# A change to a kernel

A Trainium2 kernel in raw Bass. Each change is traced through the code before it is run; then its result is given, and at the end why.

## The inputs

From the reference program:

~~~python
kernel_name = 'mk_pixart_seq_d4_seqx_r8_6cc8f3'
~~~

The reference program's inputs, by name, type and shape:

~~~text
x: float32 [32, 100, 128]
cond_1024: float32 [32, 128]
ctx_1024: float32 [32, 1444, 128]
L0_xcond_W_mod: float32 [128, 768]
L0_xcond_b_mod: float32 [768]
L0_xcond_W_qkv: float32 [128, 384]
L0_xcond_b_qkv: float32 [384]
L0_xcond_W_proj: float32 [128, 128]
L0_xcond_b_proj: float32 [128]
L0_xcond_W_qc: float32 [128, 128]
L0_xcond_b_qc: float32 [128]
L0_xcond_W_kvc: float32 [128, 256]
L0_xcond_b_kvc: float32 [256]
L0_xcond_W_cproj: float32 [128, 128]
L0_xcond_b_cproj: float32 [128]
L0_xcond_W_mlp1: float32 [128, 512]
L0_xcond_b_mlp1: float32 [512]
L0_xcond_W_mlp2: float32 [512, 128]
L0_xcond_b_mlp2: float32 [128]
L1_xcond_ln1_g: float32 [128]
L1_xcond_ln1_b: float32 [128]
L1_xcond_aff1_w: float32 [128, 256]
L1_xcond_aff1_b: float32 [256]
L1_xcond_ln2_g: float32 [128]
L1_xcond_ln2_b: float32 [128]
L1_xcond_aff2_w: float32 [128, 256]
L1_xcond_aff2_b: float32 [256]
L1_xcond_sa_qw: float32 [128, 128]
L1_xcond_sa_qb: float32 [128]
L1_xcond_sa_kw: float32 [128, 128]
L1_xcond_sa_kb: float32 [128]
L1_xcond_sa_vw: float32 [128, 128]
L1_xcond_sa_vb: float32 [128]
L1_xcond_sa_ow: float32 [128, 128]
L1_xcond_sa_ob: float32 [128]
L1_xcond_ca_qw: float32 [128, 128]
L1_xcond_ca_qb: float32 [128]
L1_xcond_ca_kw: float32 [128, 128]
L1_xcond_ca_kb: float32 [128]
L1_xcond_ca_vw: float32 [128, 128]
L1_xcond_ca_vb: float32 [128]
L1_xcond_ca_ow: float32 [128, 128]
L1_xcond_ca_ob: float32 [128]
L1_xcond_ffn_w1: float32 [128, 512]
L1_xcond_ffn_b1: float32 [512]
L1_xcond_ffn_w2: float32 [512, 128]
L1_xcond_ffn_b2: float32 [128]
L2_xcond_ln_gamma: float32 [128]
L2_xcond_ln_beta: float32 [128]
L2_xcond_Wq: float32 [128, 128]
L2_xcond_Wk: float32 [128, 128]
L2_xcond_Wv: float32 [128, 128]
L2_xcond_router_W: float32 [384, 3]
L2_xcond_router_b: float32 [3]
L2_xcond_e_w1: float32 [3, 384, 256]
L2_xcond_e_b1: float32 [3, 256]
L2_xcond_e_w2: float32 [3, 256, 128]
L2_xcond_e_b2: float32 [3, 128]
L2_xcond_gate_w1: float32 [384, 128]
L2_xcond_gate_b1: float32 [128]
L2_xcond_gate_w2: float32 [128, 128]
L2_xcond_gate_b2: float32 [128]
L2_xcond_out_w: float32 [128, 128]
L2_xcond_out_b: float32 [128]
L3_xcond_adaln_w: float32 [128, 768]
L3_xcond_adaln_b: float32 [768]
L3_xcond_qkv_w: float32 [128, 384]
L3_xcond_qkv_b: float32 [384]
L3_xcond_sa_proj_w: float32 [128, 128]
L3_xcond_sa_proj_b: float32 [128]
L3_xcond_q_w: float32 [128, 128]
L3_xcond_q_b: float32 [128]
L3_xcond_kv_w: float32 [128, 256]
L3_xcond_kv_b: float32 [256]
L3_xcond_ca_proj_w: float32 [128, 128]
L3_xcond_ca_proj_b: float32 [128]
L3_xcond_fc1_w: float32 [128, 512]
L3_xcond_fc1_b: float32 [512]
L3_xcond_fc2_w: float32 [512, 128]
L3_xcond_fc2_b: float32 [128]
~~~

## The kernel

This version passes the check below. Parts that the changes do not touch are left out, as marked.

~~~python
import concourse.bass as bass
from concourse import mybir
from contextlib import ExitStack
F32 = mybir.dt.float32
BF16 = mybir.dt.bfloat16
ACT = mybir.ActivationFunctionType
ALU = mybir.AluOpType
AX = mybir.AxisListType
P = 128
B = 32
N = 100
S = 1444
T = B * N
HEADS = 16
HD = P // HEADS
CH = 4 * N
# ... lines 17 to 19 left out
PAIRS = HEADS // 2
# ... lines 21 to 26 left out
VW = HD + 1
SCALE = float(HD) ** -0.5
UNROLL = 4
LAG = 3
# ... lines 31 to 34 left out
CROWS = HD * len(SLOT_K)
# ... lines 36 to 39 left out
def wait(eng, sem, value):
    if isinstance(value, int) and value <= 0:
        return
    eng.wait_ge(sem, value)
class Batch:
    def __init__(self, i, off, lag):
        self.i, self.off, self.lag = i, off, lag
        self.b, self.s, self.r = i * lag + off, off % lag, i + off // lag
    def prev(self):
        return Batch(self.i, self.off - 1, self.lag)
def tok(buf, c, n=CH):
    return buf[:, bass.ds(c * n, n)]
def bank(g, c):
    return g.ps[:, bass.ds(c * BANK, CH)]
# ... lines 54 to 65 left out
        for k, (w, src) in enumerate(zip(weights, sources)):
            ins = g.nc.tensor.matmul(bank(g, c), w, src(c), start=(k == 0), stop=(k == len(weights) - 1))
        ins.then_inc(full, 1)
def dve_center(g, dve, src, xc, mean_full, centered):
    for c in chunks(dve):
        dve.wait_ge(mean_full, c + 1)
        g.nc.vector.tensor_tensor(tok(xc, c), tok(src, c), bank(g, c), ALU.subtract).then_inc(centered, 1)
# ... lines 73 to 88 left out
def pool_normalize(g, pool, xc, sq, rstd_ready, normed):
    for c in chunks(pool):
        pool.wait_ge(rstd_ready, c + 1)
        g.nc.gpsimd.tensor_tensor(tok(xc, c), tok(xc, c), tok(sq, c), ALU.mult).then_inc(normed, 1)
def dve_modulate(g, dve, xn, mul, add, normed, modulated):
    for c in chunks(dve):
        dve.wait_ge(normed, c + 1)
        for b in batches_of(c):
            g.nc.vector.tensor_scalar(tok(xn, b, N), tok(xn, b, N), mul[:, bass.ds(b, 1)], add[:, bass.ds(b, 1)],
                                      ALU.mult, ALU.add).then_inc(modulated, 1)
def act_split(g, act, f, parts, f_ready, high, rest, middle):
    for c in chunks(act):
        act.wait_ge(f_ready, c + 1)
        g.nc.scalar.activation(parts[:, 0, bass.ds(c * CH, CH)], tok(f, c), ACT.Copy).then_inc(high, 1)
    for c in chunks(act):
        act.wait_ge(rest, c + 1)
        g.nc.scalar.activation(parts[:, 1, bass.ds(c * CH, CH)], tok(f, c), ACT.Copy).then_inc(middle, 1)
def pool_split(g, pool, f, parts, high, rest, middle, low):
    for c in chunks(pool):
        pool.wait_ge(high, c + 1)
        g.nc.gpsimd.tensor_tensor(tok(f, c), tok(f, c), parts[:, 0, bass.ds(c * CH, CH)],
                                  ALU.subtract).then_inc(rest, 1)
    for c in chunks(pool):
        pool.wait_ge(middle, c + 1)
        g.nc.gpsimd.tensor_tensor(parts[:, 2, bass.ds(c * CH, CH)], tok(f, c),
                                  parts[:, 1, bass.ds(c * CH, CH)], ALU.subtract).then_inc(low, 1)
def sp_parts_out(g, sp, parts, dram, low, stored):
    for c in chunks(sp):
        sp.wait_ge(low, c + 1)
        sp.dma_start(dram[:, :, bass.ds(c * CH, CH)], parts[:, :, bass.ds(c * CH, CH)]).then_inc(stored, 16)
# ... lines 119 to 143 left out
def setup_phase(g, x, cond):
    nc = g.nc
    with ExitStack() as st:
# ... lines 147 to 152 left out
        with nc.Block() as block:
# ... lines 154 to 176 left out
            def _(dve):
# ... lines 178 to 180 left out
                nc.vector.tensor_scalar(g.csilu[:, :], g.csilu[:, :], 0.5, 0.5, ALU.mult, ALU.add).then_inc(ccopied, 1)
                dve.wait_ge(ccopied, 2)
                nc.vector.tensor_tensor(g.csilu[:, :], g.csilu[:, :], g.condT[:, :], ALU.mult).then_inc(ccopied, 1)
# ... lines 184 to 220 left out
def permute_phase(g, sb, weights, biases):
    nc = g.nc
    perm, wq, wk, b2 = sb("perm", [P, P]), sb("perm_wq", [P, P]), sb("perm_wk", [P, P]), sb("perm_b", [P, 2])
    out = lambda t: t[:, :].rearrange("p (e d j) -> p e d j", e=2, d=HD)
    src = lambda w: w.rearrange("p (e j d) -> p e d j", e=2, d=HD)
# ... lines 226 to 242 left out
def l1_mod_phase(g, pairs):
    nc = g.nc
    with ExitStack() as st:
        sem = Sems(g, st)
        done = sem("mod_folded")
        with nc.Block() as block:
            @block.vector
            def _(dve):
                n = 0
                for gamma, beta, ln_g, ln_b in pairs:
                    nc.vector.scalar_tensor_tensor(out=beta, in0=gamma, scalar=ln_b, in1=beta,
                                                   op0=ALU.mult, op1=ALU.add).then_inc(done, 1)
                    n += 1
                    dve.wait_ge(done, n)
                    nc.vector.tensor_scalar(gamma, gamma, ln_g, None, ALU.mult).then_inc(done, 1)
                    n += 1
def project_phase(g, src, xn, eps, mod, projections, residual=None, norm=True, attn=None):
    nc = g.nc
    with ExitStack() as st:
# ... lines 262 to 282 left out
        with nc.Block() as block:
# ... lines 284 to 296 left out
            def _(dve):
# ... lines 298 to 305 left out
                for i, (w, bias, dram, scale) in enumerate(projections):
                    for c in chunks(dve):
# ... lines 308 to 310 left out
                        nc.vector.tensor_scalar(tok(sq, c), bank(g, c), bias, scale, ALU.add,
                                                ALU.mult).then_inc(f_ready[i], 1)
# ... lines 313 to 342 left out
def pe_attention_close(g, pe, attn, A):
    pe_linear(g, pe, [attn["w"]], [lambda c: tok(g.oT, c)], A.o_ready, 1, None, A.full)
def dve_attention_close(g, dve, attn, A):
    nc = g.nc
    for c in chunks(dve):
        nc.vector.reciprocal(tok(g.den, c), tok(g.den, c)).then_inc(A.recip, 1)
# ... lines 349 to 353 left out
    else:
        for c in chunks(dve):
            dve.wait_ge(A.bank_read, c + 1)
            for b in batches_of(c):
                nc.vector.scalar_tensor_tensor(out=tok(g.xT, b, N), in0=tok(g.den, b, N),
                                               scalar=attn["gate"][:, bass.ds(b, 1)], in1=tok(g.xT, b, N),
                                               op0=ALU.mult, op1=ALU.add).then_inc(A.gated, 1)
def pool_attention_close(g, pool, A):
    for c in chunks(pool):
        pool.wait_ge(A.recip, c + 1)
        g.nc.gpsimd.tensor_tensor(tok(g.oT, c), tok(g.oT, c), tok(g.den, c), ALU.mult).then_inc(A.divided, 1)
def act_attention_close(g, act, attn, A):
    for c in chunks(act):
        act.wait_ge(A.divided, c + 1)
        g.nc.scalar.activation(tok(g.oT, c), tok(g.oT, c), ACT.Identity, bias=attn["vb"]).then_inc(A.o_ready, 1)
    if attn["gate"] is None:
        return
    for c in chunks(act):
        act.wait_ge(A.full, c + 1)
        g.nc.scalar.activation(tok(g.den, c), bank(g, c), ACT.Identity, bias=attn["b"]).then_inc(A.bank_read, 1)
def mlp_phase(g, attn, eps, mod, w1, b1, w2, b2, gelu, gate):
    nc = g.nc
    with ExitStack() as st:
# ... lines 377 to 380 left out
        hidden = [g.oT, g.den, sq, h2]
# ... lines 382 to 388 left out
        with nc.Block() as block:
# ... lines 390 to 401 left out
            def _(dve):
# ... lines 403 to 411 left out
                                                       in1=tok(g.xT, c), op0=ALU.add, op1=ALU.add).then_inc(x_done, 1)
                else:
                    for c in chunks(dve):
                        dve.wait_ge(y_read, c + 1)
                        for b in batches_of(c):
                            nc.vector.scalar_tensor_tensor(out=tok(g.xT, b, N), in0=tok(xn, b, N),
                                                           scalar=gate[:, bass.ds(b, 1)], in1=tok(g.xT, b, N),
                                                           op0=ALU.mult, op1=ALU.add).then_inc(x_done, 1)
            @block.gpsimd
            def _(pool):
                pool_attention_close(g, pool, A)
                pool_normalize(g, pool, xn, sq, rstd_ready, normed)
            @block.scalar
            def _(act):
                act_attention_close(g, act, attn, A)
                act_square(g, act, xn, sq, centered, squared)
                act_std(g, act, sq, var_read, std_ready)
                for m in range(4):
                    for c in chunks(act):
                        act.wait_ge(h_full[m], c + 1)
                        if m == 0:
                            act.wait_ge(modulated, B)
                        nc.scalar.activation(tok(hidden[m], c), bank(g, c), gelu,
                                             bias=b1[:, m:m + 1]).then_inc(h_ready[m], 1)
                if gate is not None:
                    for c in chunks(act):
                        act.wait_ge(y_full, c + 1)
                        nc.scalar.activation(tok(xn, c), bank(g, c), ACT.Identity, bias=b2).then_inc(y_read, 1)
def self_attention_phase(g, wv, xn):
    nc, ps = g.nc, g.ps
# ... lines 442 to 448 stand in the diff
    with ExitStack() as st:
        sem = Sems(g, st)
        sb = lambda name, shape, dt=F32: st.enter_context(nc.sbuf_tensor(f"{name}_{g.serial}", shape, dt))
        qextra = sb("qextra", [ROWS, PAIRS, 2 * CH], BF16)
        queries = [g.kst[1], g.kst[2], qextra]
        keys = g.kst[0]
        vals = [sb(f"vals{s}", [N, GB, HEADS, VW]) for s in range(LAG)]
        xb = [sb(f"xb{s}", [P, CH]) for s in range(LAG)]
# ... lines 457 to 475 stand in the diff
            ins.then_inc(v_full, 1)
        def pe_max(k, t):
            b, s, r = k.b, k.s, k.r
# ... lines 479 to 485 stand in the diff
            for i in range(4):
                h = 4 * (t % 4) + i
                o = M_BANK + BANK * (t % 2) + N * i
                q0, k0 = CH * (h % 2) + N * bb, CH * s + N * bb
                ins = nc.tensor.matmul(ps[0:N, o:o + N], queries[s][0:SROWS, h // 2, q0:q0 + N],
# ... lines 491 to 497 stand in the diff
        def pe_scores(k, n):
            b, s, r = k.b, k.s, k.r
            bb, hf = n // 2, n % 2
            if n == 0:
                wait(g.pe, neg_loaded[s], 16 * MROWS * (r + 1))
            else:
                wait(g.pe, exp_done, H * b + n - 1)
            k0 = CH * s + N * bb
            for jj in range(4):
                o = ST_BANK + (2 * hf + jj // 2) * BANK + 2 * N * (jj % 2)
                both = queries[s][0:ROWS, 4 * hf + jj, 0:2 * CH].rearrange("p (e n) -> p e n", e=2)[:, :, N * bb:N * bb + N]
                ins = nc.tensor.matmul(ps[0:N, o:o + 2 * N].rearrange("p (e n) -> p e n", e=2),
                                       keys[0:ROWS, 4 * hf + jj, k0:k0 + N], both, start=True, stop=True)
            ins.then_inc(st_full, 1)
        def pe_values(k, n):
            b, s, r = k.b, k.s, k.r
            bb, hf = n // 2, n % 2
            if hf == 0:
                wait(g.pe, o_read, GB * b + bb - 1)
            if n == 0:
                wait(g.pe, v_read, b + 1)
            wait(g.pe, exp_done, H * b + n + 1)
            for i in range(8):
                h = 8 * hf + i
                q = 32 * (h % 4)
                o = O_BANKS[bb % 2] + N * (h // 4)
                ins = nc.tensor.matmul(ps[q:q + VW, o:o + N], vals[s][:, bb, h, :], probs[hf][0:N, N * i:N * i + N],
                                       start=(hf == 0 and i < 4), stop=True, skip_group_check=True)
            ins.then_inc(pv_done, 1)
        def pe_group(k3, k2=None):
            done = 0
            for n in range(H):
                pe_scores(k3, n)
                if k2 is not None:
                    for t in range(done, tiles_by(n)):
                        pe_max(k2, t)
                    done = tiles_by(n)
                if n:
                    pe_values(k3, n - 1)
                if k2 is not None and n == TURN_M:
                    pe_turn_max(k2)
                    pe_tokens_values(k2)
            pe_values(k3, H - 1)
        def act_values(k):
            wait(g.act, v_full, k.b + 1)
            nc.scalar.activation(vals[k.s][:, :, :, 0:HD],
# ... lines 544 to 549 stand in the diff
                wait(g.act, pv_done, H * k3.b + max(n - 1, 0))
                src = ps[0:N, (2 * hf) * BANK:(2 * hf + 2) * BANK].rearrange("p (k n) -> p k n", k=2)[:, :, 0:CH]
# ... lines 552 to 557 stand in the diff
            nc.vector.tensor_reduce(maxima[:, t // 4, c:c + 4], ps[0:N, at:at + CH].rearrange("p (h k) -> p h k", h=4),
# ... lines 559 to 579 stand in the diff
            if k3 is None:
                for t in range(MT):
                    dve_max(k2, t)
                dve_negmax(k2)
                return
            done = 0
            for n in range(H):
                if k2 is not None:
                    for t in range(done, tiles_by(n)):
                        dve_max(k2, t)
                    done = tiles_by(n)
                if n % 2 == 0 and n:
                    dve_out(k3, n // 2 - 1)
                if k2 is not None and n == TURN_M:
                    dve_negmax(k2)
            dve_out(k3, GB - 1)
        def pool_tokens(k):
            wait(g.pool, v_full, k.b - LAG + 1)
            nc.gpsimd.tensor_tensor(xb[k.s][:, :], tok(xn, k.b), g.zero[:, 0:1].to_broadcast([P, CH]), ALU.add).then_inc(tokens_ready, 1)
        def sp_stacks(k):
            b, s, r, sp = k.b, k.s, k.r, g.sp
            wait(sp, st_full, H * (b - LAG + 1))
            for slot, part in enumerate(Q_PARTS):
                for e in range(2):
                    src = g.qscr[:, part, bass.ds(b * CH, CH)].rearrange("(j q) n -> q j n", q=16)[8 * e:8 * e + 8]
                    at = 16 * slot + 8 * e
                    sp.dma_start(queries[s][at:at + 8, :, CH * e:CH * e + CH], src).then_inc(q_loaded[s], 16)
            for slot, part in enumerate(K_PARTS):
                src = g.kall[:, part, bass.ds(b * CH, CH)].rearrange("(j q) n -> q j n", q=16)
                sp.dma_start(keys[16 * slot:16 * slot + 16, :, CH * s:CH * s + CH], src).then_inc(k_loaded[s], 16)
        def sp_negmax(k):
            s, sp = k.s, g.sp
            wait(sp, neg_steps, 4 * k.b + 4)
            for e in range(2):
# ... lines 614 to 635 stand in the diff
        with nc.Block() as block:
            @block.tensor
            def _(pe):
                g.pe = pe
                pe.wait_ge(set_up, SET_UP)
                for t in range(MT):
                    pe_max(known(0), t)
                pe_turn_max(known(0))
                pe_tokens_values(known(0))
                pe_group(known(0), known(1))
                for i in range(loops):
                    for u in range(1, LAG + 1):
                        pe_group(at(i, u), at(i, u + 1))
                pe_group(known(G - 1))
            @block.scalar
            def _(act):
                g.act = act
                act.wait_ge(set_up, SET_UP)
                act_values(known(0))
                act_group(known(0), known(1))
                for i in range(loops):
# ... lines 657 to 662 stand in the diff
                nc.vector.memset(qextra[:, :, :], 0.0).then_inc(cleared, 1)
                for o in O_BANKS:
                    nc.vector.memset(ps[:, o:o + CH], 0.0).then_inc(set_up, 1)
                for s in range(LAG):
                    nc.vector.memset(vals[s][:, :, :, HD:VW], 1.0).then_inc(set_up, 1)
                dve_group(None, known(0))
                dve_group(known(0), known(1))
                for i in range(loops):
                    for u in range(1, LAG + 1):
                        dve_group(at(i, u), at(i, u + 1))
                dve_group(known(G - 1))
            @block.gpsimd
            def _(pool):
                g.pool = pool
                for b in range(LAG):
                    pool_tokens(known(b))
                for b in range(LAG, G):
                    pool_tokens(known(b))
            @block.sync
            def _(sp):
                g.sp = sp
                sp_stacks(known(0))
                sp_stacks(known(1))
                sp_negmax(known(0))
                sp.wait_ge(cleared, 1)
                for b in range(G):
                    if b == 1:
                        for i in range(loops - 1):
                            for u in range(1, LAG + 1):
                                sp_group(at(i, u), at(i, u + 1), at(i, u + 2))
# ... lines 693 to 699 stand in the diff
        self.b = i * lag + u
    def k(self, ahead):
        u = self.u + ahead
        if not self.looped and not 0 <= u < B:
            return None
        return Batch(self.i, u, self.lag)
def ring_tables(kt_tiles, skips):
    place, at = {}, 0
    order = []
    for kt, tiles in enumerate(kt_tiles):
        for tile in tiles:
            if tile in skips:
                at += 1
            place[tile] = at
            order.append(tile)
            at += 1
    assert at % 3 == 0
    older = {}
    for tile in order:
        same = [t for t in order if place[t] % 3 == place[tile] % 3]
        i = same.index(tile)
        older[tile] = [(t, 0) for t in reversed(same[:i])] + [(t, -1) for t in reversed(same)]
    return place, older
def cross_attention_phase(g, wk, kb, wv, normed):
    nc, ps = g.nc, g.ps
    kts = KTS
    KT = len(kts)
    H2 = 2 * KT
    widths, starts = [482, 482, 480], [0, 482, 964]
    MT = HEADS * 3
# ... lines 730 to 743 left out
    with ExitStack() as st:
        sem = Sems(g, st)
        sb = lambda name, shape, dt=F32: st.enter_context(nc.sbuf_tensor(f"{name}_{g.serial}", shape, dt))
        vals = [sb(f"vals{s}", [P, KT, HEADS, VW]) for s in range(LAG)]
        probs = [[sb(f"probs{i}{hf}", [P, 8 * N]) for hf in range(2)] for i in range(2)]
        spare = sb("spare", [1, 2])
        osb = [sb(f"osb{s}", [P, CH]) for s in range(LAG)]
        maxima = sb("maxima", [N, MT])
        rowmax = sb("rowmax", [N, HEADS])
        nparts = sb("nparts", [HEADS, 3, N], BF16)
# ... lines 754 to 761 left out
        slots = lambda name: [sem(f"{name}{s}") for s in range(LAG)]
        ctx_loaded, ctx_ready = slots("ctx_loaded"), sem("ctx_ready")
# ... lines 764 to 766 left out
        k_written, k_loaded = slots("k_written"), slots("k_loaded")
        qst_loaded, neg_loaded = slots("qstack_loaded"), slots("negmax_loaded")
        m_full, m_read, rowmax_ready, neg_steps = sem("max_full"), sem("max_read"), sem("rowmax_ready"), sem("negmax_steps")
        t_full = sem("turn_full")
        st_full, exp_done, pv_done = sem("scores_full"), sem("exp_done"), sem("pv_done")
        o_read, o_moved = sem("o_read"), slots("o_moved")
# ... lines 773 to 775 left out
        def slot_rows(s, e, first, n):
            return g.kscr[s].rearrange("(e r d) (j n) -> e (d j) r n", e=2, d=HD, j=PAIRS)[e, :, first:first + n]
        def max_tile(slot, x):
            return (slot.k(1), x + MAX_A) if x < MT - MAX_A else (slot.k(2), x - (MT - MAX_A))
        def prep_batch(slot, name):
            return slot.k(2) if name[0] == "V" else slot.k(3)
        def pe_ring_free(slot, tile):
            for t, back in older[tile]:
                if t == "turn":
                    k = slot.k(1 + back)
                    if k is not None:
                        wait(g.pe, neg_steps, 4 * (k.b + 1))
# ... lines 788 to 793 left out
                else:
                    k = slot.k((1 if t < MT - MAX_A else 2) + back)
                    if k is not None:
                        wait(g.pe, m_read, MT * k.b + (t + MAX_A) % MT + 1)
# ... lines 798 to 827 left out
        def pe_max(slot, x):
# ... lines 829 to 832 left out
            if t == 0:
                wait(g.pe, k_loaded[s], 16 * (r + 1))
# ... lines 835 to 841 left out
        def pe_turn_max(slot):
# ... lines 843 to 848 left out
            nc.tensor.transpose(ps[0:HEADS, at:at + N], rowmax[:, :], g.ident[0:N, 0:N]).then_inc(t_full, 1)
        def pe_scores(k, n):
            b, s, r = k.b, k.s, k.r
            kt, hf = n // 2, n % 2
            if n == 0:
                wait(g.pe, neg_loaded[s], 16 * 6 * (r + 1))
# ... lines 855 to 860 left out
        def pe_values(k, kt):
            b, s, r = k.b, k.s, k.r
            if kt == 0:
                wait(g.pe, o_read, b)
                wait(g.pe, p_read, S1 * b + PREP_INDEX["V2"] + 1)
            wait(g.pe, exp_done, H2 * b + 2 * kt + 2)
            for hf in range(2):
                for e in range(2):
                    for jj in range(4):
                        h, q = 8 * e + 4 * hf + jj, 32 * jj
                        o = O_BANK + N * (2 * e + hf)
                        ins = nc.tensor.matmul(ps[q:q + VW, o:o + N], vals[s][:, kt, h, :],
# ... lines 873 to 876 left out
        def pe_slot(slot):
            k, before = slot.k(0), slot.k(-1)
            for kt in range(KT):
# ... lines 880 to 884 left out
                if kt == 0 and before is not None:
                    pe_values(before, KT - 1)
# ... lines 887 to 894 left out
        def act_prep(slot, name):
# ... lines 896 to 912 left out
            else:
# ... lines 914 to 917 left out
                ins = nc.scalar.activation(vals[s][:, k0:k0 + full, :, 0:HD],
                                           ps[:, at:at + 128 * full].rearrange("p (k h d) -> p k h d", k=full, h=HEADS),
                                           ACT.Copy)
                if i == 2:
                    n = kts[-1]
                    ins = nc.scalar.activation(vals[s][0:n, KT - 1, :, 0:HD],
                                               ps[0:n, at + 384:at + 512].rearrange("p (h d) -> p h d", h=HEADS),
# ... lines 925 to 962 left out
        def dve_max(slot, x):
# ... lines 964 to 967 left out
            wait(dve, m_full, MT * k.b + t + 1)
# ... lines 969 to 973 left out
            nc.vector.reduce_max(maxima[:, col:col + 1], ps[0:N, at:at + widths[c]], AX.X).then_inc(m_read, 1)
        def dve_rowmax(k):
            dve = g.dve
            wait(dve, m_read, MT * (k.b + 1))
# ... lines 978 to 980 left out
        def dve_negmax(k):
            b, dve = k.b, g.dve
            at = bank_of("turn")
            top, rest = ps[0:HEADS, at:at + N], ps[0:HEADS, at + N:at + 2 * N]
            p = k.prev()
            wait(dve, t_full, b + 1)
            wait(dve, neg_loaded[p.s], 16 * 6 * (p.r + 1))
            nc.vector.tensor_scalar(nparts[:, 0, :], top, -1.0, None, ALU.mult).then_inc(neg_steps, 1)
            wait(dve, neg_steps, 4 * b + 1)
            nc.vector.scalar_tensor_tensor(out=rest, in0=top, scalar=-1.0, in1=nparts[:, 0, :],
                                           op0=ALU.mult, op1=ALU.subtract).then_inc(neg_steps, 1)
            wait(dve, neg_steps, 4 * b + 2)
            nc.vector.tensor_copy(nparts[:, 1, :], rest).then_inc(neg_steps, 1)
            wait(dve, neg_steps, 4 * b + 3)
            nc.vector.tensor_tensor(nparts[:, 2, :], rest, nparts[:, 1, :], ALU.subtract).then_inc(neg_steps, 1)
        def dve_out(k):
            wait(g.dve, pv_done, KT * (k.b + 1))
            nc.vector.tensor_copy(osb[k.s][:, :], ps[:, O_BANK:O_BANK + CH]).then_inc(o_read, 1)
        def dve_slot(slot):
            before, k1, k4 = slot.k(-1), slot.k(1), slot.k(4)
            for x in range(MT):
                dve_max(slot, x)
                if x == 2 and before is not None:
                    dve_out(before)
                if x == MT - MAX_A - 1 and k1 is not None:
# ... lines 1006 to 1008 left out
                if normed and k4 is not None:
                    if 4 <= x < 4 + KT:
                        dve_stats(k4, x - 4)
                    if x == MT - 8:
                        dve_aggregate(k4)
                    if x == MT - 3:
                        dve_ctx_rstd(k4)
        def pool_copy(out, src):
            return nc.gpsimd.tensor_tensor(out, src, g.zero[0:src.shape[0], 0:1].to_broadcast(list(src.shape)), ALU.add)
        def pool_norm(k):
# ... lines 1019 to 1022 left out
            for step, (column, op) in enumerate(((meanvar[:, :, 0:1], ALU.subtract), (rstd[:, :].unsqueeze(2), ALU.mult))):
                if step:
                    wait(pool, ctx_ready, 4 * b + 2)
                nc.gpsimd.tensor_tensor(ctok[s][:, 0:last, :], ctok[s][:, 0:last, :],
                                        column[:, 0:last, :].to_broadcast([P, last, P]), op).then_inc(ctx_ready, 1)
                nc.gpsimd.tensor_tensor(ctok[s][0:n, last, :], ctok[s][0:n, last, :],
                                        column[0:n, last, :].to_broadcast([n, P]), op).then_inc(ctx_ready, 1)
        def pool_split_keys(k):
# ... lines 1031 to 1033 left out
            p = k.prev()
# ... lines 1035 to 1037 left out
            nc.gpsimd.tensor_tensor(kf[:, :], kf[:, :], parts[:, 0, :], ALU.subtract).then_inc(split, 1)
# ... lines 1039 to 1041 left out
            nc.gpsimd.tensor_tensor(parts[:, 2, :], kf[:, :], parts[:, 1, :], ALU.subtract).then_inc(parts_ready, 1)
        def pool_slot(slot):
            k3, k4 = slot.k(3), slot.k(4)
            if k3 is not None:
                pool_split_keys(k3)
            if normed and k4 is not None:
                pool_norm(k4)
        def sp_load_ctx(k):
# ... lines 1050 to 1053 left out
            sp.dma_start(ctok[s][:, 0:full, :], g.ctx[bass.ds(b, 1), 0:128 * full, :].rearrange("a (k p) c -> p (a k) c", p=P)).then_inc(ctx_loaded[s], 16)
            sp.dma_start(ctok[s][0:kts[-1], full, :], g.ctx[bass.ds(b, 1), 128 * full:S, :].rearrange("a p c -> p (a c)")).then_inc(ctx_loaded[s], 16)
        def sp_stacks(k):
# ... lines 1057 to 1060 left out
            sp.dma_start(g.kst[s][:, :, :].rearrange("p j n -> p (j n)"), g.kscr[s]).then_inc(k_loaded[s], 16)
            for e in range(2):
                for part, (first, copies) in enumerate(Q_SLOTS):
                    for slot in range(first, first + copies):
                        at = QHALF * e + HD * slot
                        sp.dma_start(g.qst[s][at:at + HD, :, N * e:N * e + N],
                                     g.qx[bass.ds(b, 1), e, part].rearrange("a (d j) n -> (a d) j n", j=PAIRS)).then_inc(qst_loaded[s], 16)
        def sp_negmax(k):
            b, s, r = k.b, k.s, k.r
            sp = g.sp
            wait(sp, neg_steps, 4 * b + 4)
            for e in range(2):
                for part in range(3):
                    at = QHALF * e + CROWS + part
                    sp.dma_start(g.qst[s][at:at + 1, :, N * e:N * e + N], nparts[8 * e:8 * e + 8, part, :]).then_inc(neg_loaded[s], 16)
# ... lines 1076 to 1082 left out
        def sp_out(k):
            b, s, r = k.b, k.s, k.r
            sp = g.sp
            wait(sp, o_read, b + 1)
            sp.dma_start(g.oscr[s], osb[s][:, :]).then_inc(o_moved[s], 16)
            wait(sp, o_moved[s], 144 * r + 16)
            src = g.oscr[s].rearrange("(c r) (a n) -> a c r n", r=32, n=N)
            for a in range(4):
                sp.dma_start(g.oT[32 * a:32 * a + 32, bass.ds(b * N, N)], src[a, :, 0:HD, :]).then_inc(o_moved[s], 16)
                sp.dma_start(g.den[32 * a:32 * a + 32, bass.ds(b * N, N)],
                             src[a, :, HD:HD + 1, :].to_broadcast([4, HD, N])).then_inc(o_moved[s], 16)
        def sp_slot(slot):
# ... lines 1095 to 1098 left out
            if slot.k(-1) is not None:
                sp_out(slot.k(-1))
# ... lines 1101 to 1105 left out
        known = lambda b: Slot(0, b, LAG, False)
        looped = lambda i, u: Slot(i, u, LAG, True)
        first = known(0).k(0)
        with nc.Block() as block:
# ... lines 1110 to 1135 left out
            def _(dve):
                g.dve = dve
                nc.vector.memset(ps[:, O_BANK:O_BANK + CH], 0.0).then_inc(ones, 1)
                for s in range(LAG):
                    nc.vector.memset(vals[s][:, KT - 1, :, :], 0.0).then_inc(zeros, 1)
                    nc.vector.memset(vals[s][:, 0:KT - 1, :, HD:VW], 1.0).then_inc(ones, 1)
                    dve.wait_ge(zeros, s + 1)
                    nc.vector.memset(vals[s][0:kts[-1], KT - 1, :, HD:VW], 1.0).then_inc(ones, 1)
# ... lines 1144 to 1175 left out
            def _(sp):
# ... lines 1177 to 1194 left out
                sp_out(known(B - 1).k(0))
                for s in range(LAG):
                    sp.wait_ge(o_moved[s], 144 * len(range(s, B, LAG)))
def l2_query_phase(g, nx, u, gamma, beta, eps, wq, wkT):
    nc = g.nc
    with ExitStack() as st:
# ... lines 1201 to 1206 left out
        with nc.Block() as block:
# ... lines 1208 to 1214 left out
            def _(dve):
# ... lines 1216 to 1218 left out
                for c in chunks(dve):
                    dve.wait_ge(normed, c + 1)
                    nc.vector.tensor_scalar(tok(nx, c), tok(nx, c), gamma, beta, ALU.mult, ALU.add).then_inc(affine, 1)
# ... lines 1222 to 1234 left out
def l2_attention_phase(g, u):
    nc, ps = g.nc, g.ps
# ... lines 1237 to 1239 left out
    with ExitStack() as st:
        sem = Sems(g, st)
        sb = lambda name, shape, dt=F32: st.enter_context(nc.sbuf_tensor(f"{name}_{g.serial}", shape, dt))
# ... lines 1243 to 1253 left out
        def sp_load(sp, k):
            b, s, r = k.b, k.s, k.r
            wait(sp, e_full, b - LAG + 1)
            sp.dma_start(ctok[s][:, 0:full, :], g.ctx[bass.ds(b, 1), 0:128 * full, :].rearrange("a (k p) c -> p (a k) c", p=P)).then_inc(ctx_loaded[s], 16)
            sp.dma_start(ctok[s][0:kts[-1], full, :], g.ctx[bass.ds(b, 1), 128 * full:S, :].rearrange("a p c -> p (a c)")).then_inc(ctx_loaded[s], 16)
# ... lines 1259 to 1305 left out
        def dve_scores(dve, k):
# ... lines 1307 to 1311 left out
            nc.vector.tensor_scalar(nmx[s][:, :], mx[s][:, :], -1.0, None, ALU.mult).then_inc(nmx_done, 1)
        def dve_normalize_weights(dve, k):
# ... lines 1314 to 1317 left out
            nc.vector.tensor_scalar(pq[s][:, :], pq[s][:, :], inv[s][:, 0:1], None, ALU.mult).then_inc(p_norm, 1)
# ... lines 1319 to 1331 left out
        def dve_out(dve, k):
            b, s, r = k.b, k.s, k.r
            wait(dve, e_full, b + 1)
            nc.vector.tensor_copy(g.oT[:, bass.ds(b * N, N)], ps[:, E_BANK:E_BANK + N]).then_inc(e_read, 1)
        def pool_query(pool, k):
            b, s, r = k.b, k.s, k.r
            wait(pool, s_full, b - 1)
            nc.gpsimd.tensor_tensor(ub[s][:, :], u[:, bass.ds(b * N, N)], g.zero[:, 0:1].to_broadcast([P, N]), ALU.add).then_inc(u_ready, 1)
        at = lambda i, off: Batch(i, off, LAG)
        known = lambda b: Batch(0, b, LAG)
# ... lines 1342 to 1401 left out
def l2_experts_phase(g, nx, w):
    nc = g.nc
    E = 3
    with ExitStack() as st:
        sem = Sems(g, st)
        sb = lambda name: st.enter_context(nc.sbuf_tensor(f"{name}_{g.serial}", [P, T], F32))
        probs = [sb(f"router{e}") for e in range(E)]
        top, h0, h1, routed, term = sb("top"), sb("h0"), sb("h1"), sb("routed"), sb("term")
        ev = g.den
        anchor = lambda c: g.condT[:, bass.ds(c * 4, 4)].unsqueeze(2).to_broadcast([P, 4, N])
# ... lines 1412 to 1420 left out
        o_full, o_read, x_done = sem("delta_full"), sem("delta_read"), sem("x_done")
        with nc.Block() as block:
            @block.tensor
            def _(pe):
                pe_linear(g, pe, [w["wv"]], [lambda c: tok(g.oT, c)], None, 1, None, ev_full)
                free = ev_read
                for e in range(E):
                    pe_linear(g, pe, [w["router"][:, k, e:e + 1].to_broadcast([P, P]) for k in range(3)], combined,
# ... lines 1429 to 1465 left out
            def _(dve):
# ... lines 1467 to 1469 left out
                for c in chunks(dve):
                    dve.wait_ge(r_read[1], c + 1)
                    nc.vector.tensor_tensor(tok(top, c), tok(probs[0], c), tok(probs[1], c), ALU.max).then_inc(top1, 1)
                for c in chunks(dve):
                    dve.wait_ge(r_read[2], c + 1)
                    dve.wait_ge(top1, c + 1)
                    nc.vector.tensor_tensor(tok(top, c), tok(top, c), tok(probs[2], c), ALU.max).then_inc(top2, 1)
                for c in chunks(dve):
                    dve.wait_ge(top2, c + 1)
                    for e in range(E):
                        nc.vector.tensor_tensor(tok(probs[e], c), tok(probs[e], c), tok(top, c), ALU.subtract).then_inc(less, 1)
                for c in chunks(dve):
                    dve.wait_ge(exped, E * (c + 1))
                    nc.vector.tensor_tensor(tok(top, c), tok(probs[0], c), tok(probs[1], c), ALU.add).then_inc(sum1, 1)
                for c in chunks(dve):
                    dve.wait_ge(sum1, c + 1)
                    nc.vector.tensor_tensor(tok(top, c), tok(top, c), tok(probs[2], c), ALU.add).then_inc(sum2, 1)
                for c in chunks(dve):
                    dve.wait_ge(sum2, c + 1)
                    nc.vector.reciprocal(tok(top, c), tok(top, c)).then_inc(inv, 1)
                for c in chunks(dve):
                    dve.wait_ge(inv, c + 1)
                    for e in range(E):
                        nc.vector.tensor_tensor(tok(probs[e], c), tok(probs[e], c), tok(top, c), ALU.mult).then_inc(weights, 1)
                for e in range(E):
                    for c in chunks(dve):
# ... lines 1496 to 1499 left out
                        nc.vector.scalar_tensor_tensor(out=tok(routed if e == 0 else term, c), in0=bank(g, c),
                                                       scalar=w["b2"][:, e:e + 1], in1=tok(probs[e], c),
                                                       op0=ALU.add, op1=ALU.mult).then_inc(y_read[e], 1)
                for c in chunks(dve):
                    dve.wait_ge(o_full, c + 1)
                    dve.wait_ge(added[E - 1], c + 1)
                    nc.vector.scalar_tensor_tensor(out=tok(term, c), in0=bank(g, c), scalar=w["ob"], in1=tok(h1, c),
                                                   op0=ALU.add, op1=ALU.mult).then_inc(o_read, 1)
                for c in chunks(dve):
                    dve.wait_ge(o_read, c + 1)
# ... lines 1510 to 1548 left out
def transformer_layer(g, a, pre, names, eps, l1):
    nc = g.nc
    with ExitStack() as st:
        g.serial += 1
        sb = lambda name, shape: st.enter_context(nc.sbuf_tensor(f"{name}_{pre}", shape, F32))
# ... lines 1554 to 1609 left out
def router_layer(g, a):
    nc = g.nc
    get = lambda n: a[f"L2_xcond_{n}"]
    with ExitStack() as st:
        sb = lambda name, shape: st.enter_context(nc.sbuf_tensor(f"{name}_L2", shape, F32))
# ... lines 1615 to 1623 left out
        rb = load("rb", get("router_b").rearrange("(a e) -> a e", a=1).to_broadcast([P, 3]), [P, 3])
        w1 = load("ew1", get("e_w1").rearrange("e (k p) r -> p (e k) r", p=P), [P, 9, 2 * P])
        b1 = load("eb1", get("e_b1").rearrange("e (r p) -> p (e r)", p=P), [P, 6])
        w2 = load("ew2", get("e_w2").rearrange("e (k p) h -> p (e k) h", p=P), [P, 6, P])
        b2 = load("eb2", get("e_b2").rearrange("e p -> p e"), [P, 3])
        g1, gb1 = load("g1", weight(get("gate_w1")), [P, 3, P]), load("gb1", row(get("gate_b1")), [P, 1])
        g2, gb2 = load("g2", get("gate_w2"), [P, P]), load("gb2", row(get("gate_b2")), [P, 1])
        ow, ob = load("ow", get("out_w"), [P, P]), load("ob", row(get("out_b")), [P, 1])
        load_phase(g, loads, [])
        with ExitStack() as s2:
            sem = Sems(g, s2)
            turned, copied = sem("wk_turned"), sem("wk_copied")
            with nc.Block() as block:
                @block.tensor
                def _(pe):
                    nc.tensor.transpose(g.ps[:, 0:P], wk[:, :], g.ident[:, :]).then_inc(turned, 1)
                @block.vector
                def _(dve):
                    dve.wait_ge(turned, 1)
                    nc.vector.tensor_copy(wkT[:, :], g.ps[:, 0:P]).then_inc(copied, 1)
        nx = sb("nx", [P, T])
        l2_query_phase(g, nx, g.den, gamma[:, 0:1], beta[:, 0:1], 1e-5, wq[:, :], wkT[:, :])
        l2_attention_phase(g, g.den)
        l2_experts_phase(g, nx, dict(wv=wv[:, :], router=router, rb=rb, w1=w1[:].rearrange("p (e k) r -> p e k r", e=3),
                                     b1=b1, w2=w2[:].rearrange("p (e k) r -> p e k r", e=3), b2=b2, g1=g1, gb1=gb1[:, 0:1],
                                     g2=g2[:, :], gb2=gb2[:, 0:1], out=ow[:, :], ob=ob[:, 0:1]))
def program(nc, a, out, layers=(0, 1, 2, 3)):
    g = Ctx()
    g.nc, g.serial = nc, 0
    g.ctx = a["ctx_1024"]
    g.qscr = nc.dram_tensor("q_parts", (P, 3, T), BF16).ap()
# ... lines 1655 to 1661 stand in the diff
        g.ps = st.enter_context(nc.psum_tensor("ps", [P, 8 * BANK], F32))
        g.xT, g.oT, g.den = sb("xT", [P, T]), sb("oT", [P, T]), sb("den", [P, T])
        g.ident, g.meaner = sb("ident", [P, P]), sb("meaner", [P, P])
        g.eps6, g.zero = sb("eps6", [P, 1]), sb("zero", [P, 1])
        g.condT, g.csilu = sb("condT", [P, B]), sb("csilu", [P, B])
        setup_phase(g, a["x"], a["cond_1024"])
        n0 = dict(qkv="W_qkv", bqkv="b_qkv", o="W_proj", bo="b_proj", q="W_qc", bq="b_qc", kv="W_kvc", bkv="b_kvc",
                  co="W_cproj", bco="b_cproj", w1="W_mlp1", b1="b_mlp1", w2="W_mlp2", b2="b_mlp2", wmod="W_mod", bmod="b_mod")
        n3 = dict(qkv="qkv_w", bqkv="qkv_b", o="sa_proj_w", bo="sa_proj_b", q="q_w", bq="q_b", kv="kv_w", bkv="kv_b",
                  co="ca_proj_w", bco="ca_proj_b", w1="fc1_w", b1="fc1_b", w2="fc2_w", b2="fc2_b", wmod="adaln_w", bmod="adaln_b")
        if 0 in layers:
            transformer_layer(g, a, "L0", n0, 1e-6, False)
        if 1 in layers:
            transformer_layer(g, a, "L1", {}, 1e-5, True)
        if 2 in layers:
            router_layer(g, a)
        if 3 in layers:
            transformer_layer(g, a, "L3", n3, 1e-6, False)
        output_phase(g, out)
def kernel(**inputs):
    import numpy as _np
    import concourse.bacc as _bacc
    from concourse import mybir as _mybir
    from concourse.bass_utils import run_bass_kernel_spmd as _run
    nc = _bacc.Bacc("TRN2", target_bir_lowering=False, num_devices=1)
    arrays, handles = {}, {}
    for name, value in inputs.items():
        arr = _np.ascontiguousarray(value)
        arrays[f"in_{name}_dram"] = arr
        handles[name] = nc.dram_tensor(f"in_{name}_dram", arr.shape, _mybir.dt.from_np(arr.dtype), kind="ExternalInput").ap()
    out = nc.dram_tensor("out_0_dram", (B, N, P), _mybir.dt.float32, kind="ExternalOutput").ap()
# ... lines 1693 to 1695 left out
~~~

## The check

Each version is built for the chip and then run in the instruction-level simulator with its race detector on. The run must end, and the outputs must be finite and agree with the reference within bounds. A version can fail by a data race, a semaphore race, a deadlock, NaN or inf, wrong values, a read of memory that it has not written, or a refusal by the build. The simulator fills memory that was never written with NaN and refuses most reads of bytes that still belong to an earlier tile.

## Change 1, to the kernel above

~~~diff
--- before.py
+++ after.py
@@ -442,7 +442,8 @@
     GB, G = CH // N, NCH
     H = 2 * GB
     MT = GB * HEADS // 4
-    LAST_M, TURN_M = 5, 5
+    LAST_M, TURN_M = 3, 3
+    OUT_N, BACK_N = 1, 4
     LD = 16 * SLOTS
     ST_BANK, O_BANKS, M_BANK = 0, (4 * BANK, 7 * BANK), 5 * BANK
     V_BANK = M_BANK + BANK
@@ -457,19 +458,19 @@
         probs = [sb(f"probs{s}", [P, 8 * N]) for s in range(2)]
         osb = [sb(f"osb{s}", [P, HEADS // 4, GB, N]) for s in range(LAG)]
         maxima = sb("maxima", [N, GB, HEADS])
-        negmax = sb("negmax", [HEADS, CH])
         nparts = sb("nparts", [HEADS, 3, CH], BF16)
         slots = lambda name: [sem(f"{name}{s}") for s in range(LAG)]
         set_up, cleared, tokens_ready = sem("set_up"), sem("extra_stack_cleared"), sem("tokens_ready")
         v_full, v_read = sem("values_full"), sem("values_read")
-        q_loaded, k_loaded, neg_loaded, o_moved = slots("q_loaded"), slots("k_loaded"), slots("negmax_loaded"), slots("o_moved")
+        q_loaded, k_loaded, neg_loaded = slots("q_loaded"), slots("k_loaded"), slots("negmax_loaded")
+        o_written, o_moved = slots("o_written"), slots("o_moved")
         m_full, m_read, neg_steps = sem("max_full"), sem("max_read"), sem("negmax_steps")
         st_full, exp_done, pv_done, o_read = sem("scores_full"), sem("exp_done"), sem("pv_done"), sem("o_read")
         SET_UP = len(O_BANKS) + LAG
         tiles_by = lambda n: min(MT, -(-MT * (n + 1) // LAST_M))
         def pe_tokens_values(k):
             wait(g.pe, tokens_ready, k.b + 1)
-            wait(g.pe, m_read, (MT + 1) * k.b + MT)
+            wait(g.pe, m_read, MT * (k.b + 1))
             for bb in range(GB):
                 ins = nc.tensor.matmul(ps[0:N, V_BANK + P * bb:V_BANK + P * bb + P], xb[k.s][:, N * bb:N * bb + N],
                                        wv, start=True, stop=True)
@@ -479,7 +480,8 @@
             if t == 0:
                 wait(g.pe, k_loaded[s], LD * (r + 1))
                 wait(g.pe, q_loaded[s], 2 * LD * (r + 1))
-            wait(g.pe, m_read, (MT + 1) * b + max(t - 1, 0))
+                wait(g.pe, neg_steps, 4 * b)
+            wait(g.pe, m_read, MT * b + max(t - 1, 0))
             if t == 1:
                 wait(g.pe, v_read, b)
             bb = t // 4
@@ -491,7 +493,7 @@
                                        keys[0:SROWS, h // 2, k0:k0 + N], start=True, stop=True)
             ins.then_inc(m_full, 1)
         def pe_turn_max(k):
-            wait(g.pe, m_read, (MT + 1) * k.b + MT)
+            wait(g.pe, m_read, MT * (k.b + 1))
             for bb in range(GB):
                 ins = nc.tensor.transpose(ps[0:HEADS, M_BANK + N * bb:M_BANK + N * bb + N], maxima[:, bb, :], g.ident[0:N, 0:N])
             ins.then_inc(m_full, 1)
@@ -544,6 +546,7 @@
                                  ps[0:N, V_BANK:V_BANK + GB * P].rearrange("p (b h d) -> p b h d", b=GB, h=HEADS),
                                  ACT.Copy).then_inc(v_read, 1)
         def act_group(k3, k2=None):
+            before = Batch(0, k3.b - 1, LAG) if k3.b else None
             for n in range(H):
                 hf = n % 2
                 wait(g.act, st_full, H * k3.b + n + 1)
@@ -552,6 +555,10 @@
                 nc.scalar.activation(probs[hf][0:N, :].rearrange("p (k n) -> p k n", k=2), src, ACT.Exp).then_inc(exp_done, 1)
                 if k2 is not None and n == TURN_M + 1:
                     act_values(k2)
+                if before is not None and n == OUT_N:
+                    act_out(before)
+                if before is not None and n == BACK_N:
+                    act_back(before)
         def dve_max(k, t):
             wait(g.dve, m_full, (MT + 1) * k.b + t + 1)
             at, c = M_BANK + BANK * (t % 2), 4 * (t % 4)
@@ -559,21 +566,22 @@
                                     AX.X, ALU.max).then_inc(m_read, 1)
         def dve_negmax(k):
             b, dve = k.b, g.dve
+            top = ps[0:HEADS, M_BANK:M_BANK + CH]
+            p = k.prev()
             wait(dve, m_full, (MT + 1) * (b + 1))
-            wait(dve, neg_steps, 4 * b)
-            nc.vector.tensor_scalar(negmax[:, :], ps[0:HEADS, M_BANK:M_BANK + CH], -1.0, None, ALU.mult).then_inc(m_read, 1)
-            wait(dve, m_read, (MT + 1) * (b + 1))
-            p = k.prev()
             wait(dve, neg_loaded[p.s], 16 * MROWS * (p.r + 1))
-            nc.vector.tensor_copy(nparts[:, 0, :], negmax[:, :]).then_inc(neg_steps, 1)
+            nc.vector.tensor_scalar(nparts[:, 0, :], top, -1.0, None, ALU.mult).then_inc(neg_steps, 1)
             wait(dve, neg_steps, 4 * b + 1)
-            nc.vector.tensor_tensor(negmax[:, :], negmax[:, :], nparts[:, 0, :], ALU.subtract).then_inc(neg_steps, 1)
+            nc.vector.scalar_tensor_tensor(out=top, in0=top, scalar=-1.0, in1=nparts[:, 0, :],
+                                           op0=ALU.mult, op1=ALU.subtract).then_inc(neg_steps, 1)
             wait(dve, neg_steps, 4 * b + 2)
-            nc.vector.tensor_copy(nparts[:, 1, :], negmax[:, :]).then_inc(neg_steps, 1)
+            nc.vector.tensor_copy(nparts[:, 1, :], top).then_inc(neg_steps, 1)
             wait(dve, neg_steps, 4 * b + 3)
-            nc.vector.tensor_tensor(nparts[:, 2, :], negmax[:, :], nparts[:, 1, :], ALU.subtract).then_inc(neg_steps, 1)
+            nc.vector.tensor_tensor(nparts[:, 2, :], top, nparts[:, 1, :], ALU.subtract).then_inc(neg_steps, 1)
         def dve_out(k, bb):
             wait(g.dve, pv_done, H * k.b + 2 * bb + 2)
+            if bb == 0:
+                wait(g.dve, o_written[k.s], 128 * k.r)
             o = O_BANKS[bb % 2]
             nc.vector.tensor_copy(osb[k.s][:, :, bb, :], ps[:, o:o + CH].rearrange("p (a n) -> p a n", n=N)).then_inc(o_read, 1)
         def dve_group(k3, k2=None):
@@ -614,22 +622,27 @@
                 for part in range(3):
                     at = SROWS + 3 * e + part
                     sp.dma_start(queries[s][at:at + 1, :, CH * e:CH * e + CH], nparts[e:HEADS:2, part, :]).then_inc(neg_loaded[s], 16)
-        def sp_out(k):
-            b, s, r, sp = k.b, k.s, k.r, g.sp
-            wait(sp, o_read, GB * (b + 1))
-            sp.dma_start(g.oself[s], osb[s][:, :, :, :].rearrange("p a b n -> p (a b n)")).then_inc(o_moved[s], 16)
-            wait(sp, o_moved[s], 144 * r + 16)
-            src = g.oself[s].rearrange("(c r) (a n) -> a c r n", r=32, n=CH)
-            for a in range(4):
-                sp.dma_start(g.oT[32 * a:32 * a + 32, bass.ds(b * CH, CH)], src[a, :, 0:HD, :]).then_inc(o_moved[s], 16)
-                sp.dma_start(g.den[32 * a:32 * a + 32, bass.ds(b * CH, CH)],
-                             src[a, :, HD:HD + 1, :].to_broadcast([4, HD, CH])).then_inc(o_moved[s], 16)
+        def act_out(k):
+            b, s, r, act = k.b, k.s, k.r, g.act
+            wait(act, o_read, GB * (b + 1))
+            wait(act, o_moved[s], 32 * r)
+            for c in range(4):
+                q = 32 * c
+                act.dma_start(g.oself[s].rearrange("(a c d) n -> c d a n", c=4, d=HD)[c],
+                              osb[s][q:q + HD, :, :, :].rearrange("p a b n -> p a (b n)")).then_inc(o_written[s], 16)
+                act.dma_start(g.dself[s].rearrange("(a c) n -> c a n", c=4)[c:c + 1],
+                              osb[s][q + HD:q + VW, :, :, :].rearrange("p a b n -> p a (b n)")).then_inc(o_written[s], 16)
+        def act_back(k):
+            b, s, r, act = k.b, k.s, k.r, g.act
+            wait(act, o_written[s], 128 * (r + 1))
+            act.dma_start(g.oT[:, bass.ds(b * CH, CH)], g.oself[s]).then_inc(o_moved[s], 16)
+            act.dma_start(g.den[:, bass.ds(b * CH, CH)],
+                          g.dself[s].unsqueeze(1).to_broadcast([HEADS, HD, CH])).then_inc(o_moved[s], 16)
         def sp_group(k3, k2, k1):
             if k1 is not None:
                 sp_stacks(k1)
             if k2 is not None:
                 sp_negmax(k2)
-            sp_out(k3)
         at = lambda i, off: Batch(i, off, LAG)
         known = lambda b: Batch(0, b, LAG) if b < G else None
         loops = (G - 2) // LAG
@@ -657,6 +670,8 @@
                     for u in range(1, LAG + 1):
                         act_group(at(i, u), at(i, u + 1))
                 act_group(known(G - 1))
+                act_out(known(G - 1))
+                act_back(known(G - 1))
             @block.vector
             def _(dve):
                 g.dve = dve
@@ -693,7 +708,7 @@
                     if not 1 <= b <= LAG * (loops - 1):
                         sp_group(known(b), known(b + 1), known(b + 2))
                 for s in range(LAG):
-                    sp.wait_ge(o_moved[s], 144 * len(range(s, G, LAG)))
+                    sp.wait_ge(o_moved[s], 32 * len(range(s, G, LAG)))
 class Slot:
     def __init__(self, i, u, lag, looped):
         self.i, self.u, self.lag, self.looped = i, u, lag, looped
@@ -1655,7 +1670,8 @@
     g.kall = nc.dram_tensor("k_parts", (P, 3, T), BF16).ap()
     g.qx = nc.dram_tensor("cross_q_parts", (B, 2, PARTS, HALF, N), BF16).ap()
     g.kscr = [nc.dram_tensor(f"ctx_k_stack{s}", (P, PAIRS * S), BF16).ap() for s in range(LAG)]
-    g.oself = [nc.dram_tensor(f"o_self_sums{s}", (P, 4 * CH), F32).ap() for s in range(LAG)]
+    g.oself = [nc.dram_tensor(f"o_self_sums{s}", (P, CH), F32).ap() for s in range(LAG)]
+    g.dself = [nc.dram_tensor(f"o_self_totals{s}", (HEADS, CH), F32).ap() for s in range(LAG)]
     g.oscr = [nc.dram_tensor(f"o_sums{s}", (P, CH), F32).ap() for s in range(LAG)]
     with ExitStack() as st:
         sb = lambda name, shape: st.enter_context(nc.sbuf_tensor(name, shape, F32))
~~~

### Trace

1. Hunks in order.
- Constants: LAST_M and TURN_M go 5 to 3; OUT_N = 1 and BACK_N = 4 are new.
- Buffers and semaphores: `negmax` is removed; `o_written` (three slots) is added.
- `pe_tokens_values`, `pe_max`, `pe_turn_max`: `m_read` now counts MT per batch; `pe_max` at t == 0 also waits `neg_steps, 4 * b`.
- `act_group`: calls `act_out(before)` at n = 1 and `act_back(before)` at n = 4.
- `dve_negmax`: works in PSUM bank 5, with `top` rewritten in place.
- `dve_out`: waits `o_written[k.s], 128 * k.r` at bb == 0.
- `sp_out` is replaced by `act_out` and `act_back` on the ScalarE queue, through `oself` (P, CH) and `dself` (HEADS, CH).
- ACT tail and SP tail waits: 32 per batch instead of 144. DRAM declarations follow.

2. Sizes. N = 100, CH = 400, GB = 4, G = 3200/400 = 8, H = 8, MT = 16, LAG = 3, loops = 2. Groups are known(0), then 1,2,3 and 4,5,6, then known(7). `tiles_by` gives 6, 11, 16 for n = 0, 1, 2, so all tiles precede n = 3, where the turn happens on both PE and DVE.

3. Does every `m_read` count agree? Only `dve_max` now increments it, 16 per batch. Tile t waits 16b + max(t-1, 0), which means tile t-2, the previous user of the same bank, has been read. For b = 1, t = 5: 20 covers batch 1 tiles 0 to 3. The turn and the values wait 16(b+1), so tiles 14 (bank 5) and 15 (bank 6) have been read. No (MT + 1) multiple of `m_read` remains; `m_full` still has 17 per batch, and `dve_max` and `dve_negmax` use 17.

4. Bank 5 now stays live through all four negmax steps. Who may write it early? After the turn, PE writes banks 0 to 3, 4/7 and 6 (`V_BANK`, 512 columns exactly). The next write to bank 5 is tile 0 of the following batch, and that waits `neg_steps, 4 * b`, all four steps of batch b-1. Tile 2 comes later on the same PE. For b = 0 the helper skips the wait. Tile 1, in bank 6, waits `v_read, b`. So bank 5 is closed at t == 0.

5. Are the negmax instructions legal and right? Step 1 reads PSUM and writes bf16 SBUF. Step 2 has `in0=top` in PSUM and `in1=nparts` in SBUF, so one PSUM tensor input, fp32 output: -top - part0, the remainder. Its write over `top` waits 4b+1, after step 1 read it. Step 3 copies the remainder after 4b+2; step 4 computes remainder - part1 after 4b+3. Same values as before.

6. The wait `neg_steps, 4 * b` at the head of `dve_negmax` is gone. Could step 1 overwrite `nparts` early? It waits `neg_loaded[p.s], 16 * MROWS * (p.r + 1)`, from DMAs issued by `sp_negmax` after `neg_steps` 4(b-1)+4. That covers both the DMA reads and old step 4. For b = 0, prev has off = -1, r = -1, a wait of 0; nothing earlier exists. For b = 4, p is batch 3, s = 0, r = 1: the second load of slot 0, correct.

7. Does the earlier turn make a cycle? Group b, n = 3: PE does scores 3, values 2, then the turn, needing m_read 16(b+2) for batch b+1. DVE at n = 2 runs its last tiles, then `dve_out(b, 0)` needing pv_done 8b+2, given by values 0 and 1 at PE n = 1 and 2. DVE n = 3 waits for the turn and for neg_loaded of batch b, already needed by PE scores 0. ACT at n = 4 waits v_full for b+1; PE issues those at n = 3, needing only exp 2. Values 4 waits o_read 4b+1, given at DVE n = 2. Tokens for b+1 wait v_full b-1. No cycle.

8. Does `act_values(k2)` at n = 4 overwrite `vals` still read? The slot's reader was batch k2-3; ACT already waited pv_done at least 8*k3.b, with k3 = k2-1. Closed. The probs wait is not altered.

9. `act_out` for batch b at n = 1 of group b+1 waits o_read 4(b+1). The fourth read needs pv_done 8b+8, from values 7 and exp 7 of batch b, already issued on ACT. No dependence on later ACT work. `before` uses `Batch(0, k3.b - 1, LAG)`: the loops are Python ranges, so k3.b = 4 gives b = 3, s = 0, r = 1. Batches 0 to 6 are stored in groups 1 to 7, and batch 7 by the tail calls: each once.

10. Could `osb[s]` be overwritten under its DMA? Batch 3 bb = 0 waits o_written[0] at 128 = 8 DMAs times 16, issued by `act_out(0)` in group 1. bb = 1 to 3 follow in DVE order. Batch 3's own stores cannot add to that semaphore before this wait, since they need o_read 16. The full multiple is awaited, so the DMA page's warning about intermediate values does not bite.

11. DRAM ordering. `act_back` waits 128(r+1), all eight writes landed, as the Trainium skill's DMA page demands for a DMA reading what another wrote. `act_out` of batch b waits o_moved[s] 32r, the two read-backs of batch b-3. Both engines' waits are on complete totals. SP's last waits are 32 times 3, 3, 2, matching batches {0,3,6}, {1,4,7}, {2,5}. They finish oT and den before the phase ends.

12. Is the layout kept? Head h sits at partitions 32*(h%4), column block a = h//4. Old: oT row 32a + 8c + r. New: `(a c d)` with c = 4, d = 8 gives 32a + 8c + d. Source [8, 4, 400] against destination [d, a, n] = [8, 4, 400]. Totals: partition q+8, [1, 4, 400], into dself row 4a + c; read back broadcast as [16, 8, 400] into 128 rows, row 8h + d. The old code put head 4a+c at 32a+8c as well. All 128 and 16 rows are written before the reads.

13. Is [128, 400] against [16, 8, 400] accepted? Element order and count agree, 51200 each; the removed lines paired [32, 400] with [4, 8, 400] in the version that built, so the builder does take such unequal shapes. The SBUF side keeps partitions in dim 0, last dims are contiguous, no cast occurs, and ScalarE may issue plain HWDGE copies. Descriptors are few.

14. SP without `sp_out`: does anything lose an order? `sp_stacks(k)` still waits st_full 8(b-2), the last reader of that slot. `sp_negmax(k)` follows it and waits neg_steps. qextra waits `cleared` before batch 2. SP can only run ahead to these waits. The removed osb protection came back in `dve_out`.

15. Weighing: no fault was found. The riskiest new access is the in-place rewrite of bank 5 by DVE against PE's next tile 0, closed by `wait(g.pe, neg_steps, 4 * b)`; next the osb reuse, closed by `wait(g.dve, o_written[k.s], 128 * k.r)`. What remains is a builder objection to the rearranged DMA patterns, which looks unlikely. The forecast is a pass.

Verdict before the run: it passes the check (chance of passing: 88 in 100).

### Result

The version passed the check. It also gave the right result on a Trainium2 chip.

## Why change 1 passed

A near version failed with a semaphore race:

~~~text
SemaphoreRace: DVE (I-2960) waits for semaphore $114 o_moved0_56 >= 144, which can be met by Activation (I-2482) (incremented it to 144) and also by Activation (I-2483) (incremented it to 160): on hardware the wait may pass after either.
~~~

From that version to this one:

~~~diff
--- before.py
+++ after.py
@@ -463,5 +463,6 @@
         set_up, cleared, tokens_ready = sem("set_up"), sem("extra_stack_cleared"), sem("tokens_ready")
         v_full, v_read = sem("values_full"), sem("values_read")
-        q_loaded, k_loaded, neg_loaded, o_moved = slots("q_loaded"), slots("k_loaded"), slots("negmax_loaded"), slots("o_moved")
+        q_loaded, k_loaded, neg_loaded = slots("q_loaded"), slots("k_loaded"), slots("negmax_loaded")
+        o_written, o_moved = slots("o_written"), slots("o_moved")
         m_full, m_read, neg_steps = sem("max_full"), sem("max_read"), sem("negmax_steps")
         st_full, exp_done, pv_done, o_read = sem("scores_full"), sem("exp_done"), sem("pv_done"), sem("o_read")
@@ -580,6 +581,6 @@
         def dve_out(k, bb):
             wait(g.dve, pv_done, H * k.b + 2 * bb + 2)
-            if bb == 0 and k.r:
-                wait(g.dve, o_moved[k.s], 160 * (k.r - 1) + 144)
+            if bb == 0:
+                wait(g.dve, o_written[k.s], 128 * k.r)
             o = O_BANKS[bb % 2]
             nc.vector.tensor_copy(osb[k.s][:, :, bb, :], ps[:, o:o + CH].rearrange("p (a n) -> p a n", n=N)).then_inc(o_read, 1)
@@ -625,13 +626,14 @@
             b, s, r, act = k.b, k.s, k.r, g.act
             wait(act, o_read, GB * (b + 1))
+            wait(act, o_moved[s], 32 * r)
             for c in range(4):
                 q = 32 * c
                 act.dma_start(g.oself[s].rearrange("(a c d) n -> c d a n", c=4, d=HD)[c],
-                              osb[s][q:q + HD, :, :, :].rearrange("p a b n -> p a (b n)")).then_inc(o_moved[s], 16)
+                              osb[s][q:q + HD, :, :, :].rearrange("p a b n -> p a (b n)")).then_inc(o_written[s], 16)
                 act.dma_start(g.dself[s].rearrange("(a c) n -> c a n", c=4)[c:c + 1],
-                              osb[s][q + HD:q + VW, :, :, :].rearrange("p a b n -> p a (b n)")).then_inc(o_moved[s], 16)
+                              osb[s][q + HD:q + VW, :, :, :].rearrange("p a b n -> p a (b n)")).then_inc(o_written[s], 16)
         def act_back(k):
             b, s, r, act = k.b, k.s, k.r, g.act
-            wait(act, o_moved[s], 160 * r + 128)
+            wait(act, o_written[s], 128 * (r + 1))
             act.dma_start(g.oT[:, bass.ds(b * CH, CH)], g.oself[s]).then_inc(o_moved[s], 16)
             act.dma_start(g.den[:, bass.ds(b * CH, CH)],
@@ -707,5 +709,5 @@
                         sp_group(known(b), known(b + 1), known(b + 2))
                 for s in range(LAG):
-                    sp.wait_ge(o_moved[s], 160 * len(range(s, G, LAG)))
+                    sp.wait_ge(o_moved[s], 32 * len(range(s, G, LAG)))
 class Slot:
     def __init__(self, i, u, lag, looped):
~~~

The easiest place to break was the reuse of `osb[s]`. The stores and the read-backs now sit on ScalarE, and DVE refills the buffer three batches later.

In the near version one semaphore, `o_moved[s]`, counted all ten DMAs of a batch: eight stores (128) and two read-backs (160). `dve_out` waited `160 * (k.r - 1) + 144`, which is 144 at r = 1. The two read-backs are issued one after the other with no wait between them. The message says I-2482 brought the count to 144 and I-2483 to 160, and that either could meet the wait. They are likely the `g.oT` and `g.den` read-backs of batch 0.

DVE needs only the eight stores to have finished reading `osb`. This version counts those on `o_written[s]` and waits `128 * k.r`, the full total at that point. Batch 3's own stores cannot add to it earlier, since `act_out` waits `o_read` 16. The read-backs count on `o_moved[s]`, which is awaited only at whole pairs: `32 * r`, and the final 96, 96 and 64.

The deciding rule fits the message: for DMAs in flight together on one semaphore, an increment that a wait does not count must be ordered after the wait or after the increments that it counts. The Trainium skill's DMA page agrees: DMAs in flight that share a semaphore can fill each other's count.

The trace in hindsight. The forecast was right. Steps 10 and 11 decided it: `osb` reuse waits for 128, eight DMAs of 16, and `act_back` and `act_out` wait for 128(r+1) and 32r. Recounted: `tiles_by` gives 6, 11, 16; batch 1 tile 5 waits for 20; the slots hold 3, 3 and 2 batches. The pass settles the doubt of steps 13 and 15 about unequal DMA shapes in the builder, and the reported chip run gave the right result. Step 11 said "complete totals" without naming the hazard of the two read-backs in flight together, which the near version shows.

To carry over. When DMA stores and read-backs move to another queue, list for each semaphore every DMA that can be in flight together, and check that each wait asks for the total of all of them, save those ordered after the wait or after the increments that it counts. If a consumer needs only the stores, look for a semaphore that counts the stores alone.
